# A change to a kernel

A Trainium2 kernel in raw Bass. Each change is traced through the code before it is run; then its result is given, and at the end why.

## The inputs

From the reference program:

~~~python
kernel_name = 'mk_vit_tower_d4_tok_img1024_r4_005dec'
~~~

The reference program's inputs, by name, type and shape:

~~~text
x: float32 [4, 512, 256, 4]
L0_tok_weight: float32 [256, 4]
L0_tok_weighted_sum: float32 [256, 256]
L0_attn_Wq: float32 [256, 256]
L0_attn_bq: float32 [256]
L0_attn_Wk: float32 [256, 256]
L0_attn_bk: float32 [256]
L0_attn_Wv: float32 [256, 256]
L0_attn_bv: float32 [256]
L0_attn_Wo: float32 [256, 256]
L0_attn_bo: float32 [256]
L0_attn_Wks: float32 [256]
L0_attn_bks: float32 []
L0_ffn_w_gate: float32 [768, 256]
L0_ffn_w_up: float32 [768, 256]
L0_ffn_w_down: float32 [256, 768]
L1_attn_wq: float32 [256, 256]
L1_attn_bq: float32 [256]
L1_attn_wk: float32 [256, 256]
L1_attn_bk: float32 [256]
L1_attn_wv: float32 [256, 256]
L1_attn_bv: float32 [256]
L1_attn_wo: float32 [256, 256]
L1_attn_bo: float32 [256]
L1_attn_gamma: float32 [256]
L1_attn_beta: float32 [256]
L1_attn_pe: float32 [1, 1250, 256]
L1_ffn_sim_matrix: float32 [256, 16]
L1_ffn_gates: float32 [16]
L1_ffn_q_proj: float32 [16, 256, 64]
L1_ffn_k_proj: float32 [16, 256, 64]
L1_ffn_v_proj: float32 [16, 256, 64]
L1_ffn_o_proj: float32 [16, 64, 256]
L2_attn_W_spin: float32 [256, 256]
L2_attn_b_spin: float32 [256]
L2_attn_W_global: float32 [256, 256]
L2_attn_W_J: float32 [256, 256]
L2_attn_beta: float32 [1]
L2_ffn_w_gate: float32 [704, 256]
L2_ffn_w_up: float32 [704, 256]
L2_ffn_w_down: float32 [256, 704]
L3_attn_qkv_w: float32 [256, 768]
L3_attn_qkv_b: float32 [768]
L3_attn_out_w: float32 [256, 256]
L3_attn_out_b: float32 [256]
L3_attn_g_attn: float32 [256]
L3_attn_b_attn: float32 [256]
L3_attn_g1: float32 [256]
L3_attn_b1: float32 [256]
L3_attn_g2: float32 [256]
L3_attn_b2: float32 [256]
L3_attn_w_ctx: float32 [256, 256]
L3_attn_w_x: float32 [256, 256]
L3_attn_b_inl: float32 [256]
L3_attn_ff_w1: float32 [256, 1024]
L3_attn_ff_b1: float32 [1024]
L3_attn_ff_w2: float32 [1024, 256]
L3_attn_ff_b2: float32 [256]
L3_ffn_attn_mask: bool [1024, 1024]
L3_ffn_Wg: float32 [256, 16]
L3_ffn_Wq: float32 [16, 256, 64]
L3_ffn_bq: float32 [16, 64]
L3_ffn_Wkv: float32 [16, 256, 128]
L3_ffn_bkv: float32 [16, 128]
L3_ffn_Wo: float32 [16, 64, 256]
L3_ffn_bo: float32 [256]
L3_ffn_ln_g: float32 [256]
L3_ffn_ln_b: float32 [256]
~~~

## The kernel

This version passes the check below. Parts that the changes do not touch are left out, as marked.

~~~python
from contextlib import ExitStack, contextmanager
import numpy as np
import concourse.bass as bass
import concourse.mybir as mybir
# ... lines 5 to 10 stand in the diff
ds = bass.ds
P = 128
B, T, C = 4, 512, 256
N = B * T
NT = N // P
CT = C // P
TPB = T // P
H, D = 16, 16
GH = 4
NG = H // GH
PARTS = 6
LN_EPS = 1e-5
NEG = -1e30
MAGIC = 12582912.0
class Core:
# ... lines 26 to 29 left out
    def load(self, eng, dst, name, sem, pattern=None, **sizes):
# ... lines 31 to 33 left out
        eng.dma_start(dst, src).then_inc(sem, 16)
# ... lines 35 to 41 left out
def stage(k, name, sems, buffers=(), psum=()):
# ... lines 43 to 45 left out
    with ExitStack() as ctx:
        bufs = {b: ctx.enter_context(nc.sbuf_tensor(f"{name}_{b}", [P, cols], dt)) for b, cols, dt in buffers}
        s = Stage(**mine, **bufs)
        s.ps = ctx.enter_context(nc.psum_tensor(f"{name}_ps", [P, 8, 512], F32))
        s.block = ctx.enter_context(nc.Block())
# ... lines 51 to 54 left out
def clear_retired(k, pool):
    for x in k.to_clear:
        pool.sem_clear(x)
class Chain:
    def __init__(self, eng, sem, per_pass=0):
        self.eng, self.sem, self.per_pass, self.n, self.base, self.offset = eng, sem, per_pass, 0, 0, 0
    def loop(self, per_pass):
        self.offset, self.per_pass = self.n, per_pass
    def start(self, i):
        self.base, self.n = i * self.per_pass + self.offset, 0
    def end(self):
        assert self.n == self.per_pass, (self.n, self.per_pass)
# ... lines 67 to 71 left out
    def link(self, ins):
        self.mark(ins)
        self.settle()
def copy_rows(ap, n):
    return ap.rearrange("p (a b) -> p a b", b=n)
class ConstantMaker:
# ... lines 78 to 83 left out
        ch = Chain(pool, s["c_pool"])
# ... lines 85 to 116 left out
    def vector(self, dve):
        nc, c, s = self.k.nc, self.c, self.s
        ch = Chain(dve, s["c_dve"])
        dve.wait_ge(s["c_made"], 1)
        nc.vector.tensor_copy(c.identb[:, :], c.ident[:, :]).then_inc(s["c_col"], 1)
# ... lines 122 to 162 left out
        def _(pool):
            clear_retired(k, pool)
            pool.wait_ge(s["w"], 32)
            nc.gpsimd.partition_broadcast(s["wd"][:, :], s["wd"][0:1, :], P).then_inc(s["wb"], 1)
            pool.wait_ge(s["wb"], 1)
            maker.gpsimd(pool)
# ... lines 169 to 207 left out
def attention(k, c, name, h, src, pre, w, out_mode, mask, x=None, ctx_out=None):
    nc = k.nc
    with ExitStack() as ctx:
        def sb(n, cols, dt=F32):
            return ctx.enter_context(nc.sbuf_tensor(f"{name}_{n}", [P, cols], dt))
# ... lines 213 to 223 left out
def attention_project(k, c, name, src, pre, w, scratch, v, ksr, x):
# ... lines 225 to 231 left out
    with stage(k, name, sems, bufs) as s:
        xn = [s["xnb"][:, i * G4:(i + 1) * G4] for i in range(2)]
        xf = [s["xfb"][:, i * CT * T:(i + 1) * CT * T] for i in range(2)]
        part = [[t_[:, i * 4 * T:(i + 1) * 4 * T] for t_ in (s["hib"], s["midb"], s["lob"])] for i in range(2)]
        V_BANKS = (4, 5, 7)
        @s.block.gpsimd
        def _(pool):
            clear_retired(k, pool)
            if x is not None and pre == "pe":
                for b in range(B):
                    pool.wait_ge(s["xn"], b + 1)
                    nc.gpsimd.tensor_copy(x[:, b * G4:(b + 1) * G4], xn[b % 2]).then_inc(s["pool"], 1)
# ... lines 244 to 300 left out
        def _(act):
# ... lines 302 to 304 left out
            for b in range(B):
# ... lines 306 to 311 left out
                for m in range(4):
# ... lines 313 to 315 left out
                    nc.scalar.activation(s["qfb"][:, m * T:(m + 1) * T], s.ps[:, 2 + m % 2, :], ACT.Identity,
                                         bias=w.bqk[:, m:m + 1], scale=0.25 if m < 2 else 1.0).then_inc(s["qf"], 1)
# ... lines 318 to 375 left out
        def _(pool):
            clear_retired(k, pool)
# ... lines 378 to 434 left out
        def _(act):
            for b in range(B):
                for kt in range(TPB):
                    n = b * TPB + kt
                    act.wait_ge(s["mt"], n + 1)
                    nc.scalar.copy(maskt[:, n * T + kt * P:(n + 1) * T], bank(b, kt)[:, kt * P:]).then_inc(s["md"], 1)
def attention_core(k, c, name, scratch, v, att, mask, maskb, maskt):
# ... lines 442 to 450 left out
    with stage(k, name, sems, bufs) as s:
        G = GH * T
# ... lines 453 to 464 left out
        def run(eng, body, ch=None):
# ... lines 466 to 505 left out
        def _(pe):
# ... lines 507 to 590 left out
            end = Step(B - 1, NG - 1)
# ... lines 592 to 594 left out
        def _(dve):
# ... lines 596 to 610 left out
            def normalise(x):
# ... lines 612 to 615 left out
                dst = att[:, ds(x.b * (TPB * C), TPB * C)].rearrange("p (t g j d) -> p t g j d", t=TPB, g=NG, j=GH)
# ... lines 617 to 645 left out
        def _(act):
# ... lines 647 to 651 left out
            def rows_out(x):
                act.wait_ge(s["mt"], x.n + 1)
                wait(act, s["rp"], x.n - 1)
                nc.scalar.copy(mrow[x.par][96:P, :], s.ps[96:P, 6, :]).then_inc(s["mc"], 1)
            def sums_out(x):
                act.wait_ge(s["ov"], 4 * x.n + 4)
                act.wait_ge(s["ot"], x.n + 1)
                nc.scalar.copy(s["osb"][:, :], s.ps[:, 7, :]).then_inc(s["of"], 1)
# ... lines 660 to 699 left out
def attention_output(k, c, name, w, att, h, out_mode, x, ctx_out):
    nc = k.nc
    with stage(k, name, ["tr", "af", "y", "yb", "yd"], [("afb", 4 * C, F32), ("yb_", 2 * C, F32)]) as s:
# ... lines 703 to 705 left out
        def _(pool):
            clear_retired(k, pool)
            for t in range(NT):
                cols = slice(t * C, (t + 1) * C)
                y = ctx_out[:, cols] if out_mode == "ctx" else s["yb_"][:, t % 2 * C:(t % 2 + 1) * C]
                pool.wait_ge(s["yb"], t + 1)
                nc.gpsimd.tensor_tensor(res[:, cols], res[:, cols], y, ALU.add).then_inc(s["yd"], 1)
        @s.block.tensor
        def _(pe):
# ... lines 715 to 722 left out
            for t in range(NT):
# ... lines 724 to 728 left out
                mm.then_inc(s["tr"], 1)
# ... lines 730 to 733 left out
        def _(act):
            for t in range(NT):
                act.wait_ge(s["tr"], t + 1)
                if t >= 4:
                    act.wait_ge(s["y"], t - 3)
                nc.scalar.copy(af[t % 4], s.ps[:, t % 4, 0:C]).then_inc(s["af"], 1)
        @s.block.vector
        def _(dve):
            for t in range(NT):
                y = ctx_out[:, t * C:(t + 1) * C] if out_mode == "ctx" else s["yb_"][:, t % 2 * C:(t % 2 + 1) * C]
                dve.wait_ge(s["y"], t + 1)
                if t >= 2 and out_mode != "ctx":
                    dve.wait_ge(s["yd"], t - 1)
                nc.vector.tensor_tensor(y, s.ps[:, 4 + t % 4, 0:C], w.bo[:, :], ALU.add).then_inc(s["yb"], 1)
def norm_tiles(k, dve, ch, s, src, dst, b, n):
# ... lines 749 to 751 left out
        last = nc.vector.bn_stats(s["stt"][:, j * 6:j * 6 + 6], src[:, ds(b * G4 + j * C, C)])
    ch.link(last)
    for j in range(TPB):
        last = nc.vector.bn_aggr(s["mv"][:, 2 * j:2 * j + 2], s["stt"][:, j * 6:j * 6 + 6])
    last.then_inc(s["var"], 1)
    dve.wait_ge(s["sd"], n + 1)
    ch.link(nc.vector.reciprocal(s["rsv"][:, :], s["sdv"][:, :]))
    for j in range(TPB):
        last = nc.vector.tensor_scalar(dst[:, ds(b * G4 + j * C, C)], src[:, ds(b * G4 + j * C, C)],
                                       s["mv"][:, 2 * j:2 * j + 1], s["rsv"][:, j:j + 1], ALU.subtract, ALU.mult)
    ch.link(last)
def norm_sd(k, c, act, s, n):
# ... lines 764 to 775 stand in the diff
    ch.mark(nc.vector.tensor_scalar(p2.bitcast(U32), a.bitcast(U32), 0x7F800000, None, ALU.bitwise_and))
    yield
    ch.settle()
    ch.mark(nc.vector.tensor_scalar(p2, p2, 1.0, None, ALU.max))
    yield
    ch.settle()
    ch.mark(nc.vector.scalar_tensor_tensor(t, p2, STEP_MAGIC, a, ALU.mult, ALU.add))
    yield
    ch.settle()
    ch.mark(nc.vector.scalar_tensor_tensor(out, p2, -STEP_MAGIC, t, ALU.mult, ALU.add))
    yield
    ch.settle()
FF = 768
FT = FF // P
def quantised_buffers(k, ctx, name):
    w = Weights()
    w.gate, w.up, w.down = (ctx.enter_context(k.nc.sbuf_tensor(f"{name}_{n}", [P, FT * C], F32))
                            for n in ("gate", "up", "down"))
    return w
class WeightQuantiser:
    SEMS = ["q_ld", "q_dve", "q_q", "q_tr", "q_cp"]
    W = FT * C
    @staticmethod
    def buffers(kind):
        W = WeightQuantiser.W
# ... lines 801 to 806 left out
        W, s = self.W, self.s
# ... lines 808 to 810 left out
    def vector(self, dve, matrices=(0, 1, 2)):
        nc, s, kind, W = self.k.nc, self.s, self.kind, self.W
        blk = 32 if kind == "int4" else 16
        NB = W // blk
        ch = self.chain = self.chain or Chain(dve, s["q_dve"])
        dve.wait_ge(s["q_ld"], 48)
        for i in matrices:
# ... lines 818 to 821 left out
            sc, inv = s["q_sc"][:, :], s["q_inv"][:, :]
# ... lines 823 to 835 left out
            nc.vector.tensor_tensor(mb, mb, spread(sc), ALU.mult).then_inc(s["q_q"], 1)
            dve.wait_ge(s["q_q"], i + 1)
    def tensor(self, pe):
        nc, s, W = self.k.nc, self.s, self.W
        for i in range(3):
# ... lines 841 to 843 left out
            for g in range(3):
# ... lines 845 to 847 left out
                for u in range(4):
                    a, b_ = (4 * g + u) % across, (4 * g + u) // across
                    last = nc.tensor.transpose(s.ps[:, self.bank + n % 4, u * P:(u + 1) * P],
                                               s["q_nat"][:, i * W + a * cols + b_ * P:i * W + a * cols + (b_ + 1) * P],
                                               self.c.ident[:, :])
                last.then_inc(s["q_tr"], 1)
    def scalar(self, act):
        nc, s, w = self.k.nc, self.s, self.w
        for n in range(9):
            act.wait_ge(s["q_tr"], n + 1)
            dst = (w.gate, w.up, w.down)[n // 3]
            nc.scalar.copy(dst[:, (n % 3) * T:(n % 3 + 1) * T], s.ps[:, self.bank + n % 4, :]).then_inc(s["q_cp"], 1)
QMAX = 32767.0
def quantised_ffn(k, c, h, w):
    nc = k.nc
# ... lines 863 to 869 stand in the diff
        def scale(ch, m, unit, s_, r_):
            if unit is not None:
                ch.link(nc.vector.tensor_scalar(col["t"], col[m], unit, 1.0 / QMAX, ALU.mult, ALU.mult))
            else:
                ch.link(nc.vector.tensor_scalar(col["t"], col[m], 1.0 / QMAX, None, ALU.mult))
            ch.link(nc.vector.tensor_scalar(col[s_], col["t"], 1e-12, None, ALU.max))
            ch.link(nc.vector.reciprocal(col[r_], col[s_]))
            if unit is not None:
                ch.link(nc.vector.tensor_scalar(col[r_], col[r_], unit, None, ALU.mult))
# ... lines 879 to 1055 stand in the diff
                @s.block.vector
                def _(dve):
                    ch = Chain(dve, s["dve"])
# ... lines 1059 to 1071 stand in the diff
                            nc.vector.scalar_tensor_tensor(h[:, t * C:(t + 1) * C], s.ps[:, t % 4, 0:C], col["so"],
                                                           h[:, t * C:(t + 1) * C], ALU.mult, ALU.add).then_inc(s["yd"], 1)
                @s.block.scalar
                def _(act):
# ... lines 1076 to 1084 stand in the diff
                        pe.wait_ge(s["o"], b + 1)
                        for j in range(TPB):
                            t = b * TPB + j
                            if t >= 4:
                                pe.wait_ge(s["yd"], t - 3)
                            for i in range(FT):
                                mm = nc.tensor.matmul(s.ps[:, t % 4, 0:C],
                                                      ob[b % 2][:, i * T + j * P:i * T + (j + 1) * P],
                                                      w.down[:, i * C:(i + 1) * C], start=i == 0, stop=i == FT - 1)
                            mm.then_inc(s["y"], 1)
G4 = TPB * C
def fetch(k, sp, sem, items):
    for buf, inp, pattern, sizes in items:
# ... lines 1098 to 1103 left out
def all_stats(k, dve, ch, s, src):
    nc = k.nc
    for t in range(NT):
        last = nc.vector.bn_stats(s["stt"][:, t * 6:(t + 1) * 6], src[:, t * C:(t + 1) * C])
    ch.link(last)
    for t in range(NT):
        last = nc.vector.bn_aggr(s["mv"][:, 2 * t:2 * t + 2], s["stt"][:, t * 6:t * 6 + 6])
    last.then_inc(s["var"], 1)
    dve.wait_ge(s["var"], 1)
    dve.wait_ge(s["sd"], 1)
    ch.link(nc.vector.reciprocal(s["rsv"][:, :], s["sdv"][:, :]))
def all_sd(k, c, act, s):
    act.wait_ge(s["var"], 1)
    k.nc.scalar.activation(s["sdv"][:, :], s["mv"][:, :].rearrange("p (t s) -> p t s", s=2)[:, :, 1], ACT.Sqrt,
                           bias=c.eps[:, 0:1]).then_inc(s["sd"], 1)
# ... lines 1119 to 1121 left out
        last = nc.vector.tensor_scalar(dst[:, t * C:(t + 1) * C], src[:, t * C:(t + 1) * C],
                                       s["mv"][:, 2 * t:2 * t + 1], s["rsv"][:, t:t + 1], ALU.subtract, ALU.mult)
# ... lines 1124 to 1130 left out
def norm_all(k, c, name, src, dst, gamma=None, beta=None, add_to=None, items=(), rows=()):
    nc = k.nc
    with stage(k, name, ["dve", "var", "sd", "gd", "bd", "done", "ld", "b"],
# ... lines 1134 to 1136 left out
            def _(sp):
                fetch(k, sp, s["ld"], items)
                sp.wait_ge(s["ld"], 16 * len(items))
# ... lines 1140 to 1153 left out
        def _(dve):
            ch = Chain(dve, s["dve"])
            def add(b):
                dve.wait_ge(s["bd"], b + 1)
                a = add_to[:, b * G4:(b + 1) * G4]
                nc.vector.tensor_tensor(a, a, dst[:, b * G4:(b + 1) * G4], ALU.add).then_inc(s["done"], 1)
# ... lines 1160 to 1172 left out
        def _(act):
            for b in range(B):
                norm_sd(k, c, act, s, b)
def pe_turn(k, c, ps, src, sem, width=C):
# ... lines 1177 to 1183 left out
def act_turn(k, act, ps, dst, wait, n, done):
    for a in range(2):
        act.wait_ge(wait, 2 * n + a + 1)
        k.nc.scalar.copy(copy_rows(dst, T)[:, :, a * 256:(a + 1) * 256], copy_rows(ps[:, a, :], 256)).then_inc(done, 1)
KP_ = ("(a p) n -> p a n", {"p": P})
def mixture(k, c, h):
    nc = k.nc
    E, HD = 16, 64
    with ExitStack() as ctx:
        def sb(n, cols, dt=F32):
            return ctx.enter_context(nc.sbuf_tensor(f"m_{n}", [P, cols], dt))
# ... lines 1195 to 1201 left out
        with stage(k, "m_w", ["sq", "nps", "sd", "dve", "sg", "low"], [("sqb", CT * E, F32), ("rn", E, F32)]) as s:
# ... lines 1203 to 1212 left out
            def _(dve):
                ch = Chain(dve, s["dve"])
                nc.vector.tensor_tensor(s["sqb"][:, :], sim[:, :], sim[:, :], ALU.mult).then_inc(s["sq"], 1)
# ... lines 1216 to 1221 left out
            def _(pe):
                pe.wait_ge(s["sq"], 1)
                for i in range(CT):
                    mm = nc.tensor.matmul(s.ps[:, 0, 0:E], c.ones[:, :], s["sqb"][:, i * E:(i + 1) * E], start=i == 0,
                                          stop=i == CT - 1)
                mm.then_inc(s["nps"], 1)
            @s.block.scalar
            def _(act):
                nc.scalar.activation(gates[:, :], gates[:, :], ACT.Sigmoid).then_inc(s["sg"], 1)
                act.wait_ge(s["nps"], 1)
                nc.scalar.activation(s["rn"][:, :], s.ps[:, 0, 0:E], ACT.Sqrt).then_inc(s["sd"], 1)
        route_and_project(k, c, x, rw, qkv, wq, sim, gates, lower, E, HD)
        mixture_attention(k, c, h, rw, qkv, wo, E, HD)
def route_and_project(k, c, x, rw, qkv, wq, sim, gates, lower, E, HD):
    nc = k.nc
    EH = E * HD
    with stage(k, "m_r", ["xs", "tr", "xf", "sq", "sd", "lg", "dve", "ex", "rwr", "pj", "pd", "pj0", "gtr"],
# ... lines 1239 to 1243 left out
        def _(pool):
            clear_retired(k, pool)
            with pool.Fori(0, B) as b:
                pool.wait_ge(s["pj0"], b + 1)
                nc.gpsimd.tensor_copy(s["xsb"][:, :], x[:, ds(b * G4, G4)]).then_inc(s["xs"], 1)
# ... lines 1249 to 1257 left out
                        mm = nc.tensor.matmul(s.ps[:, 0, j * E:(j + 1) * E], s["xfb"][:, i * T + j * P:i * T + (j + 1) * P],
                                              sim[:, i * E:(i + 1) * E], start=i == 0, stop=i == CT - 1)
# ... lines 1260 to 1286 left out
        def _(dve):
# ... lines 1288 to 1290 left out
            with dve.Fori(0, B) as b:
# ... lines 1292 to 1294 left out
                l3, g3, p3, e3 = (copy_rows(v[:, :], E) for v in (s["lgb"], s["gt"], s["pos"], s["ebuf"]))
                big, big2 = (v[:, :].rearrange("p (j e f) -> p j e f", e=E, f=E) for v in (s["big"], s["big2"]))
# ... lines 1297 to 1337 left out
def mixture_attention(k, c, h, rw, qkv, wo, E, HD):
    nc = k.nc
    EH = E * HD
    with stage(k, "m_a", ["qs", "tr", "qf", "sc", "mx", "ex", "pt", "pc", "o", "od", "dve", "mt", "mf", "y", "yd"],
# ... lines 1342 to 1348 left out
        def _(pool):
            clear_retired(k, pool)
            with pool.Fori(0, B) as b:
                pool.wait_ge(s["tr"], b + 1)
                nc.gpsimd.tensor_copy(copy_rows(s["qsb"][:, :], 2 * HD),
                                      qkv[:, ds(b * TPB * 3 * HD, TPB * 3 * HD)].rearrange("p (t n) -> p t n", n=3 * HD)
                                      [:, :, 0:2 * HD]).then_inc(s["qs"], 1)
        @s.block.tensor
        def _(pe):
            pe.sem_inc(s["tr"], 1)
            pe.sem_inc(s["yd"], 1)
# ... lines 1360 to 1411 left out
        def _(act):
            with act.Fori(0, B) as b:
# ... lines 1414 to 1416 left out
                def exponentials(j):
                    act.wait_ge(s["mx"], b * TPB + j + 1)
                    nc.scalar.activation(p[j % 2][:, 0:(j + 1) * P], s.ps[:, 1 + j % 2, 0:(j + 1) * P], ACT.Exp,
                                         bias=nm[j % 2], accum_out=den[j % 2]).then_inc(s["ex"], 1)
# ... lines 1421 to 1465 left out
def spin_attention(k, c, h, w2):
    nc = k.nc
    with ExitStack() as ctx:
        def sb(n, cols, dt=F32):
            return ctx.enter_context(nc.sbuf_tensor(f"p_{n}", [P, cols], dt))
# ... lines 1471 to 1476 left out
        S, E = sb("S", CT * N), sb("E", CT * N)
        st = sb("st", NT * C)
        W = CT * T
        with stage(k, "p_s", ["dve", "var", "sd", "xn", "tr", "xf", "sf", "sfd", "ef", "efd", "st", "std", "mfi", "gi",
# ... lines 1481 to 1488 left out
            def _(pool):
                clear_retired(k, pool)
                spread_rows(k, pool, s["ld"], items, rows, s["b"])
            @s.block.sync
            def _(sp):
                fetch(k, sp, s["ld"], items)
                quantiser.load(sp)
            @s.block.tensor
            def _(pe):
                def turn(b):
                    pe.wait_ge(s["xn"], b + 1)
                    if b:
                        pe.wait_ge(s["xf"], 2 * b)
                    pe_turn(k, c, s.ps, x[:, b * G4:(b + 1) * G4], s["tr"])
# ... lines 1503 to 1543 left out
            def _(act):
# ... lines 1545 to 1549 left out
                for b in range(B):
                    if b + 1 < B:
                        act_turn(k, act, s.ps, xf[(b + 1) % 2], s["tr"], b + 1, s["xf"])
                    for m in range(CT):
# ... lines 1554 to 1556 left out
                        nc.scalar.activation(S[:, b * W + m * T:b * W + (m + 1) * T], s.ps[:, 2 + m, :], ACT.Identity,
                                             bias=bc[:, m:m + 1], accum_out=s["sum"][:, b % 2 * CT + m:b % 2 * CT + m + 1]
# ... lines 1559 to 1611 left out
            def _(pool):
                clear_retired(k, pool)
                pool.sem_inc(s["sc"], NB)
                with pool.Fori(0, B // 2) as i:
                    for u in range(2):
                        pool.wait_ge(s["sc"], i * NB + NB)
                        nc.gpsimd.tensor_copy(es[u], E[:, ds(i * (2 * W) + u * W, W)]).then_inc(s["es"], 1)
# ... lines 1619 to 1684 left out
                        nc.vector.tensor_tensor(a, a, tho[j % 2], ALU.add).then_inc(s["yd"], 1)
# ... lines 1686 to 1700 left out
def fp4_ffn(k, c, h, w):
    nc = k.nc
    NP = NT // 2
    I = 704
    HI = I // 2
    XB, HB_ = 2 * C // 16, 2 * I // 16
    with ExitStack() as ctx:
        def sb(n, cols, dt=F32):
            return ctx.enter_context(nc.sbuf_tensor(f"f2_{n}", [P, cols], dt))
# ... lines 1710 to 1719 left out
            def _(pool):
                clear_retired(k, pool)
# ... lines 1722 to 1780 left out
                    nc.vector.tensor_tensor(d, d, s.ps[:, 7, :], ALU.add).then_inc(s["yd"], 1)
# ... lines 1782 to 1883 left out
def inertial_attention(k, c, h):
    nc = k.nc
    H4 = 1024
    HT = H4 // P
    with ExitStack() as ctx:
        def sb(n, cols, dt=F32):
            return ctx.enter_context(nc.sbuf_tensor(f"i_{n}", [P, cols], dt))
# ... lines 1891 to 1896 left out
        bi, b1, b2, g1, be1, g2, be2 = (sb("bi", CT), sb("b1", HT), sb("b2", C), sb("g1", C), sb("be1", C),
                                        sb("g2", C), sb("be2", C))
# ... lines 1899 to 1906 left out
            xf, cf, z = (inner.enter_context(nc.sbuf_tensor(f"i_{n}", [P, CT * N], F32)) for n in ("xf", "cf", "z"))
# ... lines 1908 to 1911 left out
                def _(sp):
                    fetch(k, sp, s["ld"], items)
# ... lines 1914 to 1970 left out
                    pe.sem_inc(s["mm"], 1)
# ... lines 1972 to 1999 left out
                def _(act):
                    with act.Fori(0, STEPS) as i:
                        for b in range(B):
                            act.wait_ge(s["arg"], 4 * i + b + 1)
                            nc.scalar.activation(slot(s["arg0"], b), slot(s["arg0"], b), ACT.Tanh).then_inc(s["u"], 1)
# ... lines 2005 to 2014 left out
                def _(pool):
                    clear_retired(k, pool)
# ... lines 2017 to 2028 left out
                def _(dve):
                    for n in range(NT // 2):
                        dve.wait_ge(s["tr"], n + 1)
                        d = x[:, n * 2 * C:(n + 1) * 2 * C]
                        nc.vector.tensor_tensor(d, d, s.ps[:, n % 4, :], ALU.add).then_inc(s["x"], 1)
# ... lines 2034 to 2039 left out
        xf = [s["xfb"][:, i * CT * T:(i + 1) * CT * T] for i in range(2)]
# ... lines 2041 to 2063 left out
            def turn(b):
                pe.wait_ge(s["bd"], b + 1)
                if b:
                    pe.wait_ge(s["xf"], 2 * b)
                pe_turn(k, c, s.ps, xs[:, b * G4:(b + 1) * G4], s["tr"])
# ... lines 2069 to 2111 left out
                    nc.vector.tensor_tensor(d, d, s.ps[:, 6 + n % 2, 0:C], ALU.add).then_inc(s["yd"], 1)
# ... lines 2113 to 2138 left out
                ch.link(nc.vector.tensor_tensor(s["rsv"][:, :], s["rsv"][:, :], s["rs2"][:, :], ALU.mult))
# ... lines 2140 to 2157 left out
            def _(act):
                act.wait_ge(s["var"], 1)
                nc.scalar.activation(s["sdv"][:, :], mv[:, :, 1], ACT.Sqrt, bias=c.eps[:, 0:1]).then_inc(s["sd"], 1)
                act.wait_ge(s["var"], 2)
                nc.scalar.activation(s["sdv"][:, :], s["v2"][:, :], ACT.Sqrt, bias=c.eps[:, 0:1]).then_inc(s["sd"], 1)
# ... lines 2163 to 2180 left out
def attention_weights(k, ctx, name, sparse=False, pre=None):
    nc = k.nc
    w = Weights()
    def sb(n, cols):
        return ctx.enter_context(nc.sbuf_tensor(f"{name}_{n}", [P, cols], F32))
# ... lines 2186 to 2225 left out
        def _(dve):
            dve.wait_ge(w.loaded, w.loads)
            nc.vector.tensor_scalar(w.bqk[:, 0:2], w.bqk[:, 0:2], 0.25, None, ALU.mult).then_inc(s["q"], 1)
            if sparse:
                for i in range(CT):
                    nc.vector.tensor_copy(w.wks[:, i * P:(i + 1) * P],
                                          w.wksc[:, i:i + 1].to_broadcast([P, P])).then_inc(s["b"], 1)
    return w
def build(nc, dram, out):
    k = Core(nc, dram)
    with ExitStack() as top:
        def sb(n, cols, dt=F32):
            return top.enter_context(nc.sbuf_tensor(n, [P, cols], dt))
        c = Constants()
        c.ident, c.ones, c.eps = sb("ident", P), sb("ones", P), sb("eps", 1)
        c.magic, c.minus_magic = sb("magic", 1), sb("minus_magic", 1)
        c.identb, c.fold, c.tri, c.onesb, c.lnm, c.lnlo, c.causal = (
            sb(n, P, BF16) for n in ("identb", "fold", "tri", "onesb", "lnm", "lnlo", "causal"))
        c.before, c.future = (sb(n, TPB * T, BF16) for n in ("before", "future"))
# ... lines 2245 to 2321 left out
~~~

## The check

Each version is built for the chip and then run in the instruction-level simulator with its race detector on. The run must end, and the outputs must be finite and agree with the reference within bounds. A version can fail by a data race, a semaphore race, a deadlock, NaN or inf, wrong values, a read of memory that it has not written, or a refusal by the build. The simulator fills memory that was never written with NaN and refuses most reads of bytes that still belong to an earlier tile.

## Change 1, to the kernel above

~~~diff
--- before.py
+++ after.py
@@ -5,6 +5,8 @@
 F32 = mybir.dt.float32
 BF16 = mybir.dt.bfloat16
 U32 = mybir.dt.uint32
+I16 = mybir.dt.int16
+U16 = mybir.dt.uint16
 ALU = mybir.AluOpType
 ACT = mybir.ActivationFunctionType
 AX = mybir.AxisListType
@@ -764,12 +766,6 @@
     act.wait_ge(s["var"], n + 1)
     k.nc.scalar.activation(s["sdv"][:, :], s["mv"][:, :].rearrange("p (t s) -> p t s", s=2)[:, :, 1], ACT.Sqrt,
                            bias=c.eps[:, 0:1]).then_inc(s["sd"], 1)
-def all_reduce_stage(k, s, out):
-    @s.block.gpsimd
-    def _(pool):
-        clear_retired(k, pool)
-        pool.wait_ge(s["m"], 1)
-        k.nc.gpsimd.partition_all_reduce(out, s["m1"][:, :], P, bass.bass_isa.ReduceOp.max).then_inc(s["all"], 1)
 STEP_MAGIC = 6291456.0
 TIES_DOWN = 0.99999988
 def fp4_round(nc, ch, out, a, p2, t):
@@ -863,7 +859,6 @@
     with ExitStack() as ctx:
         def sb(n, cols, dt=F32):
             return ctx.enter_context(nc.sbuf_tensor(f"f0_{n}", [P, cols], dt))
-        x = sb("x", NT * C)
         sc = sb("sc", 16)
         col = {n: sc[:, i:i + 1] for i, n in enumerate(
             ("maxx", "maxg", "maxu", "maxs", "maxo", "sx", "rx", "sg", "rg", "su", "ru", "ss", "rs", "so", "ro", "t"))}
@@ -879,177 +874,201 @@
         def integers(ch, out, v, r, top=QMAX):
             ch.link(nc.vector.tensor_scalar(out, v, r, MAGIC, ALU.mult, ALU.add))
             return nc.vector.tensor_scalar(out, out, MAGIC, top, ALU.subtract, ALU.min)
-        with stage(k, "f0n", ["dve", "var", "sd", "m", "all"],
-                   [("stt", TPB * 6, F32), ("mv", TPB * 2, F32), ("sdv", TPB, F32), ("rsv", TPB, F32),
-                    ("mx", B, F32), ("m1", 1, F32)]) as s:
-            @s.block.gpsimd
-            def _(pool):
-                clear_retired(k, pool)
-                pool.wait_ge(s["m"], 1)
-                nc.gpsimd.partition_all_reduce(col["maxx"], s["m1"][:, :], P, bass.bass_isa.ReduceOp.max).then_inc(s["all"], 1)
-            @s.block.vector
-            def _(dve):
-                ch = Chain(dve, s["dve"])
-                for b in range(B):
-                    norm_tiles(k, dve, ch, s, h, x, b, b)
-                    ch.link(nc.vector.tensor_reduce(s["mx"][:, ds(b, 1)], x[:, ds(b * TPB * C, TPB * C)], AX.X, ALU.max,
-                                                    apply_absolute_value=True))
-                nc.vector.tensor_reduce(s["m1"][:, :], s["mx"][:, :], AX.X, ALU.max).then_inc(s["m"], 1)
-            @s.block.scalar
-            def _(act):
-                for b in range(B):
-                    norm_sd(k, c, act, s, b)
         with ExitStack() as big:
             G = big.enter_context(nc.sbuf_tensor("f0_G", [P, FT * N], F32))
             U = big.enter_context(nc.sbuf_tensor("f0_U", [P, FT * N], F32))
+            Us = big.enter_context(nc.sbuf_tensor("f0_Us", [P, FT * N], BF16))
             GB = TPB * C
-            with stage(k, "f0u", ["dve", "xi", "tr", "xf", "gu", "ev", "seen", "m", "all"],
-                       [("xi0", 2 * GB, F32), ("xfb", 2 * CT * T, F32), ("mx", B * 2 * FT, F32), ("m1", 2, F32)]) as s:
-                xi = [s["xi0"][:, i * GB:(i + 1) * GB] for i in range(2)]
-                xf = [s["xfb"][:, i * CT * T:(i + 1) * CT * T] for i in range(2)]
+            with nc.sbuf_tensor("f0_x", [P, NT * C], F32) as x:
+                with stage(k, "f0n", ["dve", "var", "sd", "m", "all"],
+                           [("stt", TPB * 6, F32), ("mv", TPB * 2, F32), ("sdv", TPB, F32), ("rsv", TPB, F32),
+                            ("mx", B, F32), ("m1", 1, F32)]) as s:
+                    @s.block.gpsimd
+                    def _(pool):
+                        clear_retired(k, pool)
+                        pool.wait_ge(s["m"], 1)
+                        nc.gpsimd.partition_all_reduce(col["maxx"], s["m1"][:, :], P, bass.bass_isa.ReduceOp.max).then_inc(s["all"], 1)
+                    @s.block.vector
+                    def _(dve):
+                        ch = Chain(dve, s["dve"])
+                        for b in range(B):
+                            norm_tiles(k, dve, ch, s, h, x, b, b)
+                            ch.link(nc.vector.tensor_reduce(s["mx"][:, ds(b, 1)], x[:, ds(b * TPB * C, TPB * C)], AX.X, ALU.max,
+                                                            apply_absolute_value=True))
+                        nc.vector.tensor_reduce(s["m1"][:, :], s["mx"][:, :], AX.X, ALU.max).then_inc(s["m"], 1)
+                    @s.block.scalar
+                    def _(act):
+                        for b in range(B):
+                            norm_sd(k, c, act, s, b)
+                with stage(k, "f0u", ["dve", "xi", "tr", "xf", "gu", "ev", "seen", "m", "all"],
+                           [("xi0", 2 * GB, F32), ("xfb", 2 * CT * T, F32), ("mx", B * 2 * FT, F32), ("m1", 2, F32)]) as s:
+                    xi = [s["xi0"][:, i * GB:(i + 1) * GB] for i in range(2)]
+                    xf = [s["xfb"][:, i * CT * T:(i + 1) * CT * T] for i in range(2)]
+                    @s.block.gpsimd
+                    def _(pool):
+                        clear_retired(k, pool)
+                        pool.wait_ge(s["m"], 2)
+                        for i, m in enumerate(("maxg", "maxu")):
+                            nc.gpsimd.partition_all_reduce(col[m], s["m1"][:, i:i + 1], P,
+                                                           bass.bass_isa.ReduceOp.max).then_inc(s["all"], 1)
+                    @s.block.vector
+                    def _(dve):
+                        ch = Chain(dve, s["dve"])
+                        scale(ch, "maxx", None, "sx", "rx")
+                        def front(b):
+                            if b >= 2:
+                                dve.wait_ge(s["tr"], 2 * b - 2)
+                            integers(ch, xi[b % 2], x[:, b * GB:(b + 1) * GB], col["rx"]).then_inc(s["xi"], 1)
+                        front(0)
+                        for b in range(B):
+                            if b + 1 < B:
+                                front(b + 1)
+                            for m in range(2 * FT):
+                                n = 2 * FT * b + m
+                                dve.wait_ge(s["ev"], n + 1)
+                                q = (m % 2) * B * FT + b * FT + m // 2
+                                a = (m // 2) * N + b * T
+                                nc.vector.tensor_reduce(s["mx"][:, q:q + 1], (G, U)[m % 2][:, a:a + T], AX.X, ALU.max,
+                                                        apply_absolute_value=True).then_inc(s["seen"], 1)
+                        dve.wait_ge(s["seen"], B * 2 * FT)
+                        for i in range(2):
+                            nc.vector.tensor_reduce(s["m1"][:, i:i + 1], s["mx"][:, i * B * FT:(i + 1) * B * FT], AX.X,
+                                                    ALU.max).then_inc(s["m"], 1)
+                    @s.block.scalar
+                    def _(act):
+                        for b in range(B):
+                            for a in range(2):
+                                act.wait_ge(s["tr"], 2 * b + a + 1)
+                                nc.scalar.copy(copy_rows(xf[b % 2], T)[:, :, a * 256:(a + 1) * 256],
+                                               copy_rows(s.ps[:, a, :], 256)).then_inc(s["xf"], 1)
+                            for m in range(2 * FT):
+                                n = 2 * FT * b + m
+                                act.wait_ge(s["gu"], n + 1)
+                                at = slice((m // 2) * N + b * T, (m // 2) * N + (b + 1) * T)
+                                if m % 2 == 0:
+                                    nc.scalar.copy(G[:, at], s.ps[:, 2 + n % 6, :]).then_inc(s["ev"], 1)
+                                else:
+                                    nc.scalar.activation(Us[:, at], s.ps[:, 2 + n % 6, :], ACT.Sign)
+                                    nc.scalar.activation(U[:, at], s.ps[:, 2 + n % 6, :], ACT.Abs).then_inc(s["ev"], 1)
+                    @s.block.tensor
+                    def _(pe):
+                        def turn(b):
+                            pe.wait_ge(s["xi"], b + 1)
+                            if b:
+                                pe.wait_ge(s["xf"], 2 * b)
+                            for a in range(2):
+                                for i in range(CT):
+                                    for jj in range(2):
+                                        j = 2 * a + jj
+                                        last = nc.tensor.transpose(s.ps[:, a, i * 256 + jj * P:i * 256 + (jj + 1) * P],
+                                                                   xi[b % 2][:, j * C + i * P:j * C + (i + 1) * P],
+                                                                   c.ident[:, :])
+                                last.then_inc(s["tr"], 1)
+                        turn(0)
+                        for b in range(B):
+                            if b + 1 < B:
+                                turn(b + 1)
+                            pe.wait_ge(s["xf"], 2 * b + 2)
+                            for m in range(2 * FT):
+                                n = 2 * FT * b + m
+                                if n >= 6:
+                                    pe.wait_ge(s["ev"], n - 5)
+                                wt = (w.gate, w.up)[m % 2]
+                                for i in range(CT):
+                                    mm = nc.tensor.matmul(s.ps[:, 2 + n % 6, :],
+                                                          wt[:, i * FF + (m // 2) * P:i * FF + (m // 2 + 1) * P],
+                                                          xf[b % 2][:, i * T:(i + 1) * T], start=i == 0, stop=i == CT - 1)
+                                mm.then_inc(s["gu"], 1)
+            W = 1024
+            NW = FT * N // W
+            Gi = big.enter_context(nc.sbuf_tensor("f0_Gi", [P, FT * N], I16))
+            with stage(k, "f0q", ["dve", "sc", "gi", "ga", "sig", "sq", "g2", "ua", "g3", "o", "m", "all"],
+                       [("sigb", 2 * W, F32), ("sqb", 2 * W, U16), ("gab", 2 * W, I16), ("mx", NW, F32),
+                        ("mo", NW, F32), ("m1", 2, F32)]) as s:
+                def part(v, n):
+                    return v[:, n * W:(n + 1) * W]
+                gate_by_act, up_by_act = (5, 9), (3, 5, 7, 9)
                 @s.block.gpsimd
                 def _(pool):
                     clear_retired(k, pool)
-                    pool.wait_ge(s["m"], 2)
-                    for i, m in enumerate(("maxg", "maxu")):
-                        nc.gpsimd.partition_all_reduce(col[m], s["m1"][:, i:i + 1], P,
-                                                       bass.bass_isa.ReduceOp.max).then_inc(s["all"], 1)
-                @s.block.vector
-                def _(dve):
-                    ch = Chain(dve, s["dve"])
-                    scale(ch, "maxx", None, "sx", "rx")
-                    def front(b):
-                        if b >= 2:
-                            dve.wait_ge(s["tr"], 2 * b - 2)
-                        integers(ch, xi[b % 2], x[:, b * GB:(b + 1) * GB], col["rx"]).then_inc(s["xi"], 1)
-                    front(0)
-                    for b in range(B):
-                        if b + 1 < B:
-                            front(b + 1)
-                        for m in range(2 * FT):
-                            n = 2 * FT * b + m
-                            dve.wait_ge(s["ev"], n + 1)
-                            q = (m % 2) * B * FT + b * FT + m // 2
-                            a = (m // 2) * N + b * T
-                            nc.vector.tensor_reduce(s["mx"][:, q:q + 1], (G, U)[m % 2][:, a:a + T], AX.X, ALU.max,
-                                                    apply_absolute_value=True).then_inc(s["seen"], 1)
-                    dve.wait_ge(s["seen"], B * 2 * FT)
-                    for i in range(2):
-                        nc.vector.tensor_reduce(s["m1"][:, i:i + 1], s["mx"][:, i * B * FT:(i + 1) * B * FT], AX.X,
-                                                ALU.max).then_inc(s["m"], 1)
-                @s.block.scalar
-                def _(act):
-                    for b in range(B):
-                        for a in range(2):
-                            act.wait_ge(s["tr"], 2 * b + a + 1)
-                            nc.scalar.copy(copy_rows(xf[b % 2], T)[:, :, a * 256:(a + 1) * 256],
-                                           copy_rows(s.ps[:, a, :], 256)).then_inc(s["xf"], 1)
-                        for m in range(2 * FT):
-                            n = 2 * FT * b + m
-                            act.wait_ge(s["gu"], n + 1)
-                            dst = (G, U)[m % 2]
-                            nc.scalar.copy(dst[:, (m // 2) * N + b * T:(m // 2) * N + (b + 1) * T],
-                                           s.ps[:, 2 + n % 6, :]).then_inc(s["ev"], 1)
-                @s.block.tensor
-                def _(pe):
-                    def turn(b):
-                        pe.wait_ge(s["xi"], b + 1)
-                        if b:
-                            pe.wait_ge(s["xf"], 2 * b)
-                        for a in range(2):
-                            for i in range(CT):
-                                for jj in range(2):
-                                    j = 2 * a + jj
-                                    last = nc.tensor.transpose(s.ps[:, a, i * 256 + jj * P:i * 256 + (jj + 1) * P],
-                                                               xi[b % 2][:, j * C + i * P:j * C + (i + 1) * P],
-                                                               c.ident[:, :])
-                            last.then_inc(s["tr"], 1)
-                    turn(0)
-                    for b in range(B):
-                        if b + 1 < B:
-                            turn(b + 1)
-                        pe.wait_ge(s["xf"], 2 * b + 2)
-                        for m in range(2 * FT):
-                            n = 2 * FT * b + m
-                            if n >= 6:
-                                pe.wait_ge(s["ev"], n - 5)
-                            wt = (w.gate, w.up)[m % 2]
-                            for i in range(CT):
-                                mm = nc.tensor.matmul(s.ps[:, 2 + n % 6, :],
-                                                      wt[:, i * FF + (m // 2) * P:i * FF + (m // 2 + 1) * P],
-                                                      xf[b % 2][:, i * T:(i + 1) * T], start=i == 0, stop=i == CT - 1)
-                            mm.then_inc(s["gu"], 1)
-            W = 1024
-            NW = FT * N // W
-            with stage(k, "f0s", ["dve", "sc", "r", "g", "sig", "m", "all"],
-                       [("sig0", 4 * W, F32), ("mx", NW, F32), ("m1", 1, F32)]) as s:
-                all_reduce_stage(k, s, col["maxs"])
+                    for i, m in enumerate(("maxs", "maxo")):
+                        pool.wait_ge(s["m"], i + 1)
+                        nc.gpsimd.partition_all_reduce(col[m], s["m1"][:, i:i + 1], P, bass.bass_isa.ReduceOp.max
+                                                       ).then_inc(s["all"], 1)
                 @s.block.vector
                 def _(dve):
                     ch = Chain(dve, s["dve"])
                     scale(ch, "maxg", col["sx"], "sg", "rg")
                     scale(ch, "maxu", col["sx"], "su", "ru")
                     dve.sem_inc(s["sc"], 1)
-                    ch.loop(16)
-                    with dve.Fori(0, NW // 4) as n2:
-                        ch.start(n2)
-                        for u in range(4):
-                            g = G[:, ds(n2 * 4 * W + u * W, W)]
-                            dve.wait_ge(s["r"], 4 * n2 + u + 1)
-                            nc.vector.tensor_scalar(g, g, MAGIC, None, ALU.subtract).then_inc(s["g"], 1)
-                        for u in range(4):
-                            g, sg = G[:, ds(n2 * 4 * W + u * W, W)], s["sig0"][:, u * W:(u + 1) * W]
-                            dve.wait_ge(s["sig"], 4 * n2 + u + 1)
-                            ch.link(integers(ch, sg, sg, 65536.0, 65535.0))
-                            ch.link(nc.vector.tensor_tensor(g, g, sg, ALU.mult))
-                            ch.link(nc.vector.tensor_reduce(s["mx"][:, ds(n2 * 4 + u, 1)], g, AX.X, ALU.max,
-                                                            apply_absolute_value=True))
-                        ch.end()
-                    nc.vector.tensor_reduce(s["m1"][:, :], s["mx"][:, :], AX.X, ALU.max).then_inc(s["m"], 1)
+                    def gate_integers(n):
+                        if n < NW and n not in gate_by_act:
+                            nc.vector.tensor_scalar(part(Gi, n), part(G, n), col["rg"], None, ALU.mult
+                                                    ).then_inc(s["gi"], 1)
+                    for n in range(3):
+                        gate_integers(n)
+                    for n in range(NW):
+                        sq, ga = part(s["sqb"], n % 2), part(s["gab"], n % 2)
+                        gate_integers(n + 3)
+                        dve.wait_ge(s["sig"], n + 1)
+                        if n >= 2:
+                            dve.wait_ge(s["g2"], n - 1)
+                        nc.vector.tensor_scalar(sq, part(s["sigb"], n % 2), 65536.0, 65535.0, ALU.mult, ALU.min
+                                                ).then_inc(s["sq"], 1)
+                        dve.wait_ge(s["ga"], n + 1)
+                        dve.wait_ge(s["gi"], min(n + 4, NW))
+                        dve.wait_ge(s["sq"], n + 1)
+                        nc.vector.tensor_tensor_reduce(part(G, n), ga, sq, 1.0, 0.0, ALU.mult, ALU.max,
+                                                       s["mx"][:, n:n + 1]).then_inc(s["g2"], 1)
+                    dve.wait_ge(s["g2"], NW)
+                    nc.vector.tensor_reduce(s["m1"][:, 0:1], s["mx"][:, :], AX.X, ALU.max).then_inc(s["m"], 1)
+                    dve.wait_ge(s["all"], 1)
+                    ch.link(nc.vector.tensor_scalar(col["sg"], col["sg"], 1.0 / 65536.0, None, ALU.mult))
+                    scale(ch, "maxs", col["sg"], "ss", "rs")
+                    dve.sem_inc(s["sc"], 1)
+                    for n in range(NW):
+                        ua, g3 = part(s["gab"], n % 2), part(s["sqb"], n % 2)
+                        if n >= 2:
+                            dve.wait_ge(s["o"], n - 1)
+                        if n not in up_by_act:
+                            nc.vector.tensor_scalar(ua, part(U, n), col["ru"], None, ALU.mult).then_inc(s["ua"], 1)
+                        dve.wait_ge(s["ua"], n + 1)
+                        dve.wait_ge(s["g3"], n + 1)
+                        nc.vector.tensor_tensor_reduce(part(G, n), g3, ua, 1.0, 0.0, ALU.mult, ALU.max,
+                                                       s["mo"][:, n:n + 1]).then_inc(s["o"], 1)
+                    dve.wait_ge(s["o"], NW)
+                    nc.vector.tensor_reduce(s["m1"][:, 1:2], s["mo"][:, :], AX.X, ALU.max).then_inc(s["m"], 1)
                 @s.block.scalar
                 def _(act):
                     act.wait_ge(s["sc"], 1)
-                    with act.Fori(0, NW // 4) as n2:
-                        for u in range(4):
-                            g = G[:, ds(n2 * 4 * W + u * W, W)]
-                            nc.scalar.activation(g, g, ACT.Identity, bias=c.magic[:, 0:1], scale=col["rg"]
-                                                 ).then_inc(s["r"], 1)
-                        for u in range(4):
-                            up = U[:, ds(n2 * 4 * W + u * W, W)]
-                            nc.scalar.activation(up, up, ACT.Identity, bias=c.magic[:, 0:1], scale=col["ru"])
-                        for u in range(4):
-                            act.wait_ge(s["g"], 4 * n2 + u + 1)
-                            act.sem_inc(s["sc"], 1)
-                            nc.scalar.activation(s["sig0"][:, u * W:(u + 1) * W], G[:, ds(n2 * 4 * W + u * W, W)],
-                                                 ACT.Sigmoid, scale=col["sg"]).then_inc(s["sig"], 1)
-            with stage(k, "f0m", ["dve", "sc", "r", "m", "all"], [("mx", NW, F32), ("m1", 1, F32)]) as s:
-                all_reduce_stage(k, s, col["maxo"])
-                @s.block.vector
-                def _(dve):
-                    ch = Chain(dve, s["dve"])
-                    ch.link(nc.vector.tensor_scalar(col["sg"], col["sg"], 1.0 / 65536.0, None, ALU.mult))
-                    scale(ch, "maxs", col["sg"], "ss", "rs")
-                    dve.sem_inc(s["sc"], 1)
-                    ch.loop(2)
-                    with dve.Fori(0, NW) as n:
-                        ch.start(n)
-                        g = G[:, ds(n * W, W)]
-                        dve.wait_ge(s["r"], n + 1)
-                        ch.link(nc.vector.scalar_tensor_tensor(g, g, MAGIC, U[:, ds(n * W, W)], ALU.subtract, ALU.mult))
-                        ch.link(nc.vector.tensor_reduce(s["mx"][:, ds(n, 1)], g, AX.X, ALU.max,
-                                                        apply_absolute_value=True))
-                        ch.end()
-                    nc.vector.tensor_reduce(s["m1"][:, :], s["mx"][:, :], AX.X, ALU.max).then_inc(s["m"], 1)
-                @s.block.scalar
-                def _(act):
-                    act.wait_ge(s["sc"], 1)
-                    with act.Fori(0, NW) as n:
-                        g, up = G[:, ds(n * W, W)], U[:, ds(n * W, W)]
-                        nc.scalar.activation(up, up, ACT.Identity, bias=c.minus_magic[:, 0:1])
-                        nc.scalar.activation(g, g, ACT.Identity, bias=c.magic[:, 0:1], scale=col["rs"]
-                                             ).then_inc(s["r"], 1)
-            with stage(k, "f0d", ["dve", "sc", "r", "o", "y", "yd"], [("ob", 2 * FT * T, F32)]) as s:
-                ob = [s["ob"][:, i * FT * T:(i + 1) * FT * T] for i in range(2)]
+                    for n in range(NW):
+                        if n + 3 in gate_by_act:
+                            nc.scalar.activation(part(Gi, n + 3), part(G, n + 3), ACT.Identity, scale=col["rg"]
+                                                 ).then_inc(s["gi"], 1)
+                        act.wait_ge(s["gi"], min(n + 4, NW))
+                        if n >= 2:
+                            act.wait_ge(s["sq"], n - 1)
+                        nc.scalar.activation(part(s["sigb"], n % 2), part(Gi, n), ACT.Sigmoid, scale=col["sg"]
+                                             ).then_inc(s["sig"], 1)
+                        if n >= 2:
+                            act.wait_ge(s["g2"], n - 1)
+                        nc.scalar.activation(part(s["gab"], n % 2), part(G, n), ACT.Abs, scale=col["rg"]
+                                             ).then_inc(s["ga"], 1)
+                    act.wait_ge(s["sc"], 2)
+                    for n in range(NW):
+                        if n >= 2:
+                            act.wait_ge(s["o"], n - 1)
+                        nc.scalar.activation(part(s["sqb"], n % 2), part(G, n), ACT.Identity, scale=col["rs"]
+                                             ).then_inc(s["g3"], 1)
+                        if n + 1 in up_by_act:
+                            act.wait_ge(s["o"], n - 1)
+                            nc.scalar.activation(part(s["gab"], (n + 1) % 2), part(U, n + 1), ACT.Identity, scale=col["ru"]
+                                                 ).then_inc(s["ua"], 1)
+            with stage(k, "f0d", ["dve", "sc", "r", "x", "sgn", "o", "y", "yd"], [("oib", 2 * FT * T, I16)]) as s:
+                oi = [copy_rows(s["oib"][:, i * FT * T:(i + 1) * FT * T], T) for i in range(2)]
+                ob = [U[:, i * FT * T:(i + 1) * FT * T] for i in range(2)]
+                def batch(v, b):
+                    return copy_rows(v[:, :], N)[:, :, b * T:(b + 1) * T]
                 @s.block.gpsimd
                 def _(pool):
                     clear_retired(k, pool)
@@ -1059,13 +1078,27 @@
                     ch.link(nc.vector.tensor_tensor(col["ss"], col["ss"], col["su"], ALU.mult))
                     scale(ch, "maxo", col["ss"], "so", "ro")
                     dve.sem_inc(s["sc"], 1)
+                    def signs(b):
+                        bits = batch(Gi, b).bitcast(U16)
+                        nc.vector.tensor_tensor(bits, bits, batch(Us, b).bitcast(U16), ALU.bitwise_xor).then_inc(s["x"], 1)
+                        dve.wait_ge(s["x"], b + 1)
+                        nc.vector.tensor_scalar(bits, bits, 0x8000, 0x3F80, ALU.bitwise_and, ALU.bitwise_or
+                                                ).then_inc(s["sgn"], 1)
                     def front(b):
                         dve.wait_ge(s["r"], b + 1)
-                        nc.vector.tensor_scalar(ob[b % 2], ob[b % 2], MAGIC, None, ALU.subtract).then_inc(s["o"], 1)
+                        dve.wait_ge(s["sgn"], b + 1)
+                        if b >= 2:
+                            dve.wait_ge(s["y"], TPB * (b - 1))
+                        nc.vector.tensor_tensor(copy_rows(ob[b % 2], T), oi[b % 2], batch(Gi, b).bitcast(BF16), ALU.mult
+                                                ).then_inc(s["o"], 1)
+                    signs(0)
                     front(0)
+                    signs(1)
                     for b in range(B):
                         if b + 1 < B:
                             front(b + 1)
+                        if b + 2 < B:
+                            signs(b + 2)
                         for j in range(TPB):
                             t = b * TPB + j
                             dve.wait_ge(s["y"], t + 1)
@@ -1076,9 +1109,8 @@
                     act.wait_ge(s["sc"], 1)
                     for b in range(B):
                         if b >= 2:
-                            act.wait_ge(s["y"], TPB * (b - 1))
-                        nc.scalar.activation(copy_rows(ob[b % 2], T), copy_rows(G[:, :], N)[:, :, b * T:(b + 1) * T],
-                                             ACT.Identity, bias=c.magic[:, 0:1], scale=col["ro"]).then_inc(s["r"], 1)
+                            act.wait_ge(s["o"], b - 1)
+                        nc.scalar.activation(oi[b % 2], batch(G, b), ACT.Identity, scale=col["ro"]).then_inc(s["r"], 1)
                 @s.block.tensor
                 def _(pe):
                     for b in range(B):
~~~

### Trace

**Step 1. Inventory of the hunks.**
- Hunk 1 adds `I16` and `U16`.
- Hunk 2 deletes `all_reduce_stage`. Its two printed callers, `f0s` and `f0m`, go as well.
- Hunk 3 drops the outer `x`.
- Hunk 4, first part: `x` becomes an inner tensor around `f0n` and `f0u`. `Us` (BF16) is new, and `f0u` writes Sign to `Us` and Abs to `U` from PSUM banks 3, 5 and 7.
- Hunk 4, second part: `Gi` (I16) is new. Stage `f0q` replaces `f0s` and `f0m`, with `sigb`, `sqb`, `gab`, `mx`, `mo`, `m1` and semaphores dve, sc, gi, ga, sig, sq, g2, ua, g3, o, m, all.
- The `f0d` hunks: `oib` (I16) is new, `ob` moves into `U`, `signs` is added, and semaphores x and sgn are added.

**Step 2. Space.** FT*N = 12288 elements. G and U take 49152 bytes each; Us and Gi take 24576 each. The sum is 147456. Stage `f0q` adds 8192 + 4096 + 4096 + 48 + 48 + 8 = 16488. The printed residents are weights 3*1536*4 = 18432, h presumably 16384, `sc` 64, and constants 512 + 512 + 1792 + 8192 + 12 = 11020. The total is 209844, against about 208 KiB. The list in `build` is cut, so padding and other residents cannot be added. The printed lines give a fit. `f0u` needs 122880 + 16384 + about 16600 on top of the residents, which is less.

**Step 3. `f0u` evacuation.** `activation(Us[:, at], ..., ACT.Sign)` has no increment; the Abs after it carries `ev`. Can PE overwrite the bank under the Sign? PE waits `ev` >= n-5, and the Abs is behind the Sign in ACT's queue, which the Trainium skill's PSUM page calls strict FIFO. Existing code uses the same idea with `last` in `norm_tiles`, but the FIFO statement is what carries it. DVE reads only G and U after `ev`. Us is first read two stages later. U now holds magnitudes, so the maximum of absolute values is unchanged.

**Step 4. First loop of `f0q`, gi.** NW = 12. DVE makes Gi 0, 1, 2, then 3 at n=0 and 4 at n=1. ACT makes 5 at n=2. DVE makes 6, 7, 8 at n=3, 4, 5; ACT makes 9 at n=6; DVE makes 10 and 11 at n=7 and n=8. Can a wait on `gi` be met by the wrong increments? ACT issues chunk 5 only after its n=1 wait `gi` >= 5, which only DVE's five can meet. DVE's chunk 6 comes after its own wait >= 6, which needs all six. Chunk 9 follows ACT's n=5 wait >= 9, again all nine. Each count therefore has one meaning.

**Step 5. First loop, slots.** Sigmoid n=2 rewrites `sigb[0]` after `sq` >= 1, so chunk 0 has been read. Abs n=2 rewrites `gab[0]` after `g2` >= 1. DVE rewrites `sqb[0]` after `g2` >= 1. At n=11 the three waits are 10, which means chunk 9, the last user of slot 1, is done. The product overwrites `part(G, n)` after `ga` >= n+1 and `gi` >= n+4, so both readers of that G chunk have finished. No cycle: DVE issues Gi n+3 before it waits on `sig`.

**Step 6. Between the loops.** DVE waits `g2` >= 12, reduces, waits `all` >= 1, then scales `col["sg"]`. Is a Sigmoid still reading it? DVE has passed `sq` >= 12, which follows `sig` 12. The links settle before `sem_inc(s["sc"], 1)`, and ACT waits `sc` >= 2. `sqb` is free for g3 because `g2` is 12.

**Step 7. Second loop, `sqb`.** ACT writes g3 for n=2 into slot 0 after `o` >= 1, so product 0 is finished. For n=11 it waits 10, and product 9 is finished. Those are right.

**Step 8. Second loop, `gab`.** DVE's own ua for chunk n waits `o` >= n-1, which covers chunk n-2 in the same slot. ACT's branch writes chunk n+1:
`if n + 1 in up_by_act:` / `act.wait_ge(s["o"], n - 1)` / write `part(s["gab"], (n + 1) % 2)`.
What count frees that slot? Its former user is chunk n-1, whose product brings `o` to n. At n=2 the chunk is 3, the slot is 1, and the former user is chunk 1, which needs `o` >= 2. The code asks for 1, which product 0 alone gives.

Could another wait supply the order? ACT's preceding waits at n=2 are `sc` >= 2 and the same `o` >= 1. g3(2) has no other condition. On DVE, n=1 writes ua(1) into slot 1, waits `ua` >= 2 and `g3` >= 2, and starts `tensor_tensor_reduce` reading slot 1. After product 0, ACT is free to run g3(2) and then ua(3) into slot 1 while DVE is still writing ua(1) or reading it in product 1. Nothing orders them. A middle trip, n=4: chunk 5, slot 1, needs product 3 (`o` >= 4), gets 3. The last, n=8: chunk 9 needs `o` >= 8, gets 7. All four ACT chunks have the gap.

**Step 9. The `ua` count in the same place.** DVE's n=1 wait `ua` >= 2 expects ua(0) and ua(1), yet ACT's ua(3) may arrive after `o` >= 1, so it can stand in for ua(1). The n=2 wait >= 3 has the same ambiguity. This is a second fault with the same root, and it needs ACT to finish before DVE's short operation. The overlap of step 8 does not.

**Step 10. `f0d` values.** Sign gives 0xBF80 for negatives. XOR with Gi leaves the product's sign in bit 15; AND 0x8000, OR 0x3F80 gives bf16 plus or minus 1. The raw-bit rule of the Trainium skill's DVE operand page (scalars are raw patterns) supports these immediates. A zero Gi means a zero or negligible magnitude. `oi` in I16 stays near 32767 at most; the rounding of the conversion is not stated by the Trainium skill.

**Step 11. `f0d` order.** signs(0), front(0), signs(1); then b=0: front(1), signs(2); b=1: front(2), signs(3); b=2: front(3). `sgn` >= b+1 is always issued earlier. `ob[0]` for b=2 waits `y` >= 4, and `oi[0]` for b=2 waits `o` >= 1. `ob` uses 6144 of U's 12288 columns, and U's readers ended in `f0q`.

**Step 12. Weighing.** Most of the rewrite holds. The unordered write of `gab` slot 1 by ACT against DVE's access for chunk 1 is missing an order on every schedule, so a race detector should report it. The ambiguous `ua` wait is the rival report, and numeric damage would come later. Forecast: a data race in the second loop of `f0q`.

Verdict before the run: it fails with a data race (chance of passing: 6 in 100).

### Result

The version failed with a data race.

~~~text
RaceCondition: Single-core race (core 0)
WRITE(f0q_gab) without proper synchronization with prior op WRITE(f0q_gab) which is DVE instruction #611, but this WRITE is only synchronized with DVE instructions through #610.
Prior Instruction I-4853 : DVE TensorScalarPtr out=[dt.int16@f0q_gab_set+1024:[[2048, 128], [1, 1024]]] in=[dt.float32@f0_U_set+1024:[[12288, 128], [1, 1024]], dt.float32@f0_sc_set+10:[[16, 128], [1, 1]]] op0=AluOpType.mult reverse0=False op1=AluOpType.bypass reverse1=False apply_transpose=False is_tensor_scalar_addr=False is_scalar_tensor_tensor=False is_tensor_tensor_scan=False negate_second_output=False  update:S[f0q_ua]++1
Current Instruction I-4972 : ACT Activation wait:S[f0q_o]>=1 out=[dt.int16@f0q_gab_set+1024:[[2048, 128], [1, 1024]]] in=[dt.float32@f0_U_set+3072:[[12288, 128], [1, 1024]], 0, dt.float32@f0_sc_set+10:[[16, 128], [1, 1]], 0] func=ActivationFunctionType.Identity  update:S[f0q_ua]++1
~~~

## Trying a fix

Steps 8 and 9 found this. DVE #611 is ua(1) into slot 1 of `gab`; ACT's ua(3), with U at +3072, waits only `o` >= 1, hence sync through #610. The repair needs `o` >= n for the slot and `ua` >= n+1 so ua(3) cannot stand in for an earlier chunk.

~~~diff
--- before.py
+++ after.py
@@ -1062,5 +1062,6 @@
                                              ).then_inc(s["g3"], 1)
                         if n + 1 in up_by_act:
-                            act.wait_ge(s["o"], n - 1)
+                            act.wait_ge(s["o"], n)
+                            act.wait_ge(s["ua"], n + 1)
                             nc.scalar.activation(part(s["gab"], (n + 1) % 2), part(U, n + 1), ACT.Identity, scale=col["ru"]
                                                  ).then_inc(s["ua"], 1)
~~~

Product n-1 brings `o` to n, so slot (n+1) % 2 is free. The `ua` wait puts ACT's increment after those of chunks 0 to n, all that DVE's earlier waits count. No cycle appears: g3(n) is issued before both waits, and DVE issues ua(n) without needing any later ACT work. The remaining risk is `f0d`, not reached before: its sign bits, and the rounding into I16, which bears on the bounds. Chance of passing: 84 in 100.

The patched version passed the check.

The run confirms the two waits together; neither line ran alone, and the patched version was not run on a chip. They cure both faults. The `ua` wait is needed once the slot wait is right. It gives up an overlap: ACT's conversion of chunk n+1 can no longer run beside DVE's `ua` of chunk n. All four ACT chunks pass through these lines, and no other printed place needs mending.

## Why change 1 failed

The deciding rule comes from the message and the code: a write needs an order after every earlier access to its bytes, the other engine's unfinished write included.

The second fault has its own rule. An increment that a wait for at least a count does not count is safe when it is ordered after that wait, or after the increments which the wait counts.

Before the change, `f0m` had no such slots. ACT prepared each chunk in its own columns of `G` and `U`, and ACT alone raised `r`.

A chip could be harmed: the Trainium skill's overview says engines meet only through semaphores, so ACT may overwrite chunk 1 while product 1 reads it. That timing is not run.

The trace in hindsight. The forecast was right, and step 8 decided it.

Step 9 is false where it says "a second fault with the same root". With the `o` wait corrected to 2, ACT's chunk 3 can still raise `ua` to 3 beside chunks 0 and 1, while DVE's chunk 2 is unfinished and its wait is `ua` >= 3. That fault lies in two engines raising one semaphore with no order between them. The patched version keeps the shared semaphore and supplies the order with `act.wait_ge(s["ua"], n + 1)`.

The space sum in step 2 could count only the printed residents, and step 10 left the I16 rounding open. The patched version keeps both the sizes and the I16 buffers, so the build settles the fit, and the run shows, for the simulator only, that the outputs stay within the bounds with its rounding.

To carry over. When an engine writes ahead into a double-buffered slot, count the release from the chunk written (n+1), not from the loop index. When two engines raise one semaphore, also test whether one's increment can stand in for the other's.
